# A change to a kernel

A Trainium2 kernel in raw Bass. Each change is traced through the code before it is run; then its result is given, and at the end why.

## The inputs

The reference program's inputs, by name, type and shape:

~~~text
L0_attn_hidden_states: float32 [1, 1024, 256]
L0_attn_in_proj_w: float32 [1024, 256]
L0_attn_conv_w: float32 [512, 1, 4]
L0_attn_conv_b: float32 [512]
L0_attn_x_proj_w: float32 [160, 512]
L0_attn_dt_proj_w: float32 [512, 128]
L0_attn_dt_proj_b: float32 [512]
L0_attn_A_log: float32 [512, 16]
L0_attn_D: float32 [512]
L0_attn_out_proj_w: float32 [256, 512]
L0_ffn_weight: float32 [256, 256]
L0_ffn_gate_w: float32 [8, 256]
L0_ffn_A_w: float32 [8, 16, 256]
L0_ffn_B_w: float32 [8, 256, 16]
L0_c: float32 [1, 256]
L0_wmod: float32 [256, 1536]
L1_attn_norm1_w: float32 [256]
L1_attn_wq: float32 [256, 128]
L1_attn_wk: float32 [256, 128]
L1_attn_wv: float32 [256, 256]
L1_attn_w_ig: float32 [256, 8]
L1_attn_b_ig: float32 [8]
L1_attn_w_fg: float32 [256, 8]
L1_attn_b_fg: float32 [8]
L1_attn_w_og: float32 [256, 256]
L1_attn_mh_w: float32 [256]
L1_attn_w_out: float32 [256, 256]
L1_attn_norm2_w: float32 [256]
L1_attn_w_gate: float32 [256, 1024]
L1_attn_w_up: float32 [256, 1024]
L1_attn_w_down: float32 [1024, 256]
L1_ffn_gate_w: float32 [16, 256]
L1_ffn_w1: bfloat16 [16, 176, 256]
L1_ffn_w2: bfloat16 [16, 256, 176]
L1_ffn_w3: bfloat16 [16, 176, 256]
L1_ffn_sw1: bfloat16 [352, 256]
L1_ffn_sw2: bfloat16 [256, 352]
L1_ffn_sw3: bfloat16 [352, 256]
L1_c: float32 [1, 256]
L1_wmod: float32 [256, 1536]
~~~

## The kernel

This version passes the check below. Parts that the changes do not touch are left out, as marked.

~~~python
from contextlib import ExitStack
import concourse.bass as bass
from concourse import mybir
P = 128
T = 1024
D = 256
KC = D // P
TC = T // P
HT = 512
NH = T // HT
HC = HT // P
E = 512
EC = E // P
NS = 16
TAPS = 4
R0 = 128
E0, RL = 8, 16
H, DV = 8, 32
QR = 32
HG = 2
VE = DV + 1
FF = 1024
FC = FF // P
E1 = 16
IC = 25
RC = 22
SC = IC - RC
QD = 32
WS = 64.0
LN_EPS, RMS_EPS = 1e-5, 1e-6
CAP = 15.0
ALU = mybir.AluOpType
ACT = mybir.ActivationFunctionType
AX_X = mybir.AxisListType.X
# ... lines 35 to 37 left out
def adaln_two_layers(nc, d, out):
    ctx = ExitStack()
    with ctx:
        def sem(name):
            return ctx.enter_context(nc.semaphore(name))
        def sbt(stack, name, shape, dt=F32):
            return stack.enter_context(nc.sbuf_tensor(name, shape, dt))
# ... lines 45 to 64 left out
        small0 = sbt(ctx, "small0", [P, EC, TAPS + 3])
# ... lines 66 to 87 left out
        wx = wmix[:, sizes[0]:sizes[0] + sizes[1]].rearrange("p (j r) -> p j r", j=EC)
        wdt = wmix[:, sizes[0] + sizes[1]:]
        wmod1 = wmix[:, 0:KC * 6 * D].rearrange("p (k n) -> p k n", k=KC)
        hc = sbt(mixer, "hc", [P, EC, T])
        gate = sbt(mixer, "gate", [P, EC, T])
        dt_ = sbt(mixer, "dt_", [P, EC, T])
# ... lines 94 to 165 left out
            dwh = sbt(moe, "dwh", [P, T], BF16)
            dwr = sbt(moe, "dwr", [P, T])
            sa_ = sbt(moe, "sa_", [P, 2, HT])
            gh1 = sbt(moe, "gh1", [P, 2, HT])
            g16 = sbt(moe, "g16", [P, 2, 2, HT], F16)
            xo = sbt(moe, "xo", [P, 2, D])
        layer1.close()
        ps = ctx.enter_context(nc.psum_tensor("ps", [P, 8, HT], F32))
        def banks(b, n, rows=P):
            return ps[0:rows, b:b + n, :].rearrange("p b f -> p (b f)")
        def over(ap, shape):
            return ap.broadcast_to(shape)
        ho_head = ks[:].rearrange("p c h n -> p (c h) n")
        ho_tok = ks[:].rearrange("p c h n -> p c (h n)")
        sq_tok = qT[:].rearrange("p g t -> p (g t)").rearrange("p (a n) -> p a n", n=DV)
        names = """ld_c ld_mod0 ld_mod ln_stat ld_x0 ld_x1 ld_const ld_win ld_mix ld_ffn0 ld_attn ld_gateup ld_moe
            ld_down c_silu c_wide mod_mm mod_col gate_raw tap0_done ld_mod1 zeroed ones_ready mod_raw sp_sub ln_var ln_sd ln_norm
            ln_T ln_h in_mm in_evac conv_done hc_ready x_mm dtr_ready bc_parts dt_mm sp_exp dt_ready u_rest u_ready
            aneg_ready bc_bcast bc_copied dA_ready dbu_done scan_done cmul_dve sum_done y_evac
            out_mm f0_mm soft_arg soft_exp f0_t f0_T f0_tT f0_lora sq_ready ss_mm rms_sd w_scaled v_sb o_sb rinv_ready
            g_scaled gu_used qbd_act qbd_dve qbd_pool q_mm k_mm q_sb k_sb v_mm z_in z_tanh z_exp z_ln lif_ready
            lif_T sp_rest sp_ln relu_done sp_w z_w v_ones rows_zero sg_ready enm_ready y_gated_a y_gated_b
            var_ready dwx_zero moe_prod row_parts row_tok tok_T rr_mm w_arg w_exp kT_T ks_ready state_mm
            state_done qg_mm qw_arg qw_exp qw_ready sbd_ready s_mm g_mm arg_ready arg_masked e_ready pr_ready
            intra_mm num_ready den_ready num_sq var_sd ho_ready ho_T hoT_ready wo_mm x1_ready sq2_ready ss2_mm
            rms2_sd gu_mm sil_ready gg_ready down_mm h_hi h_split z1_mm z1_exp dw_ready dw_T dw_parts up_mm
            moe_sil g_ready ghi_ready glo_ready acc_mm x_out stored act_step dve_step""".split()
        s = {n: sem(n) for n in names}
        block = ctx.enter_context(nc.Block())
        @block.sync
        def _(sp):
            def load(dst, name, signal):
                sp.dma_start(dst, d[name]).then_inc(s[signal], 16)
            xv = d["x"].rearrange("(c p) f -> p c f", p=P)
            sp.dma_start(x[:, 0:HC, :], xv[:, 0:HC, :]).then_inc(s["ld_x0"], 16)
            sp.dma_start(x[:, HC:TC, :], xv[:, HC:TC, :]).then_inc(s["ld_x1"], 16)
            load(ident[:], "ident", "ld_const")
            load(sel[:], "sel", "ld_const")
            load(rev[:], "rev", "ld_const")
            load(small1[:], "norm_w", "ld_const")
            load(win, "win", "ld_win")
            load(small0[:], "small0", "ld_mix")
            load(alog[:], "alog", "ld_mix")
            load(wx, "wx", "ld_mix")
            load(wdt, "wdt", "ld_mix")
            sp.dma_start(wmod0[:, :, 2 * D:], d["wmod"][0][:, :, 2 * D:]).then_inc(s["ld_mod"], 16)
            load(wo0[:], "wo0", "ld_ffn0")
            load(wf0[:], "wf0", "ld_ffn0")
            load(wlb[:], "wlb", "ld_ffn0")
            sp.wait_ge(s["in_mm"], 2 * EC)
            sp.dma_start(wmod1, d["wmod"][1]).then_inc(s["ld_mod1"], 16)
            sp.wait_ge(s["out_mm"], TC)
# ... lines 218 to 234 left out
        def _(pe):
            mm = nc.tensor.matmul
            def clear(b):
                return mm(ps[:, b, :], zero16[:, 0:P], zero16[:, :], start=True, stop=False)
            wmods = (wmod0, wmod1)
            def mod_columns(l, parts, b):
                for n in parts:
                    for f in range(KC):
                        for k in range(KC):
                            lo = (0, 1, 3, 4)[n] * D + f * P
                            last = mm(ps[:, b, n * KC + f:n * KC + f + 1], wmods[l][:, k, lo:lo + P],
                                      scs[:, l, k:k + 1], start=k == 0, stop=k == KC - 1)
                return last
            def mod_gates(l, b):
                for k in range(KC):
                    gates = wmods[l][:, k, :].rearrange("p (a b f) -> p a b f", a=2, b=3)[:, :, 2, :]
                    last = mm(ps[:, b, :], scb[:, l, k, :], gates, start=k == 0, stop=k == KC - 1)
                return last
            pe.wait_ge(s["ld_mod0"], 16)
            pe.wait_ge(s["c_silu"], 1)
            mod_columns(0, (0, 1), 7).then_inc(s["mod_mm"], 1)
            def ln_transposes(n, base):
                for th in range(NH):
                    pe.wait_ge(s["ln_norm"], TC * n + HC * (th + 1))
                    for k in range(KC):
                        for c in range(HC):
                            last = nc.tensor.transpose(ps[:, base + 2 * k + th, c * P:(c + 1) * P],
                                                       xn[:, th * HC + c, k * P:(k + 1) * P], ident[:])
                    last.then_inc(s["ln_T"], 1)
            pe.wait_ge(s["ld_const"], 64)
            pe.wait_ge(s["ones_ready"], 4)
            ln_transposes(0, 0)
            pe.wait_ge(s["ln_h"], 4)
            pe.wait_ge(s["ld_win"], 16)
            pe.wait_ge(s["mod_col"], 1)
            def in_proj(g, b):
                for th in range(NH):
                    for k in range(KC):
                        last = mm(ps[:, b + th, :], win[:, k, g * P:(g + 1) * P], hT[:, k, th * HT:(th + 1) * HT],
                                  start=k == 0, stop=k == KC - 1)
                last.then_inc(s["in_mm"], 1)
            for g, b in enumerate((4, 6, 0, 2)):
                in_proj(g, b)
            pe.wait_ge(s["in_evac"], EC)
            pe.wait_ge(s["ld_mix"], 64)
            for j in range(EC):
                pe.wait_ge(s["hc_ready"], j + 1)
                for th in range(NH):
                    rhs = hc[:, j, th * HT:(th + 1) * HT]
                    mm(ps[:, th, :], wx[:, j, 0:R0], rhs, start=j == 0, stop=j == EC - 1)
                    last = mm(ps[0:3 * QD, 2 + th, :], wx[:, j, R0:R0 + 3 * QD], rhs, start=j == 0, stop=j == EC - 1)
            last.then_inc(s["x_mm"], 1)
            pe.wait_ge(s["dtr_ready"], 1)
            for j, b in enumerate((4, 6, 0, 2)):
                if b == 2:
                    pe.wait_ge(s["bc_parts"], 1)
                for th in range(NH):
                    last = mm(ps[:, b + th, :], wdt[:, j * P:(j + 1) * P], dtr[:, th * HT:(th + 1) * HT],
                              start=True, stop=True)
                last.then_inc(s["dt_mm"], 1)
            pe.wait_ge(s["ld_mod"], 16)
            pe.wait_ge(s["relu_done"], 1)
            mod_columns(0, (2, 3), 4)
            pe.wait_ge(s["c_wide"], 1)
            mod_gates(0, 5).then_inc(s["mod_mm"], 1)
            for g, b in enumerate((6, 0, 2, 4)):
                if b == 4:
                    pe.wait_ge(s["gate_raw"], 1)
                else:
                    pe.wait_ge(s["relu_done"], g + 2)
                in_proj(EC + g, b)
            pe.wait_ge(s["bc_parts"], 1)
            pe.wait_ge(s["in_evac"], 2 * EC)
            for th in range(NH):
                def bcast(n, r, h):
                    toks = bcp[:, h * HT:(h + 1) * HT]
                    mm(ps[:, 4 + r % 2, :], sel[:, n, :], toks, start=True, stop=True)
                    mm(ps[:, 6 + r % 2, :], sel[:, n + NS, :], toks, start=True, stop=True)\
                        .then_inc(s["bc_bcast"], 1)
                def group(i, last_group):
                    for r in range(4):
                        n = 4 * i + r
                        it = NS * th + n
                        if not (last_group and th == NH - 1):
                            pe.wait_ge(s["bc_copied"], it + 3)
                            if last_group:
                                bcast(r, r, th + 1)
                            else:
                                bcast(n + 4, r, th)
                        pe.wait_ge(s["cmul_dve"], it + 1)
                        for j in range(EC):
                            last = mm(ps[:, j, :], ident[:], dA[:, r, j, :], start=False, stop=last_group and r == 3)
                        last.then_inc(s["sum_done"], 1)
                if th == 0:
                    for n in range(4):
                        if n >= 2:
                            pe.wait_ge(s["bc_copied"], n - 1)
                        bcast(n, n, 0)
                else:
                    pe.wait_ge(s["y_evac"], th)
                for j in range(EC):
# ... lines 336 to 340 left out
            for c in range(TC):
                if c == 0:
                    pe.wait_ge(s["y_gated_a"], 1)
                if c == HC:
                    pe.wait_ge(s["y_gated_b"], 1)
                for j in range(EC):
                    last = mm(ps[:, (4 + c) % 8, 0:D], hc[:, j, c * P:(c + 1) * P], wo0[:, j, :],
                              start=j == 0, stop=j == EC - 1)
                last.then_inc(s["out_mm"], 1)
# ... lines 350 to 376 left out
            def values_and_gates(c):
                b = 2 * (c % 3)
                if c >= 3:
                    pe.wait_ge(s["v_sb"], c - 2)
                    pe.wait_ge(s["o_sb"], c - 2)
                for k in range(KC):
                    mm(ps[:, b, 0:D + 2 * H], hT[:, k, c * P:(c + 1) * P], wvif[:, k, :], start=k == 0, stop=k == KC - 1)
                for k in range(KC):
                    last = mm(ps[:, b + 1, 0:D], hT[:, k, c * P:(c + 1) * P], wog[:, k, :], start=k == 0, stop=k == KC - 1)
                last.then_inc(s["v_mm"], 1)
            def project(w, g, b):
                for th in range(NH):
                    for k in range(KC):
                        last = mm(ps[:, b + th, :], w[:, k, g * P:(g + 1) * P],
                                  hT[:, k, th * HT:(th + 1) * HT], start=k == 0, stop=k == KC - 1)
                return last
            pe.wait_ge(s["gate_raw"], 2)
            for c in range(3):
                values_and_gates(c)
# ... lines 396 to 411 left out
            for a in range(2):
                for t in range(TC):
                    last = nc.tensor.transpose(ps[0:3 * QD, 4 * (1 - a) + t // HC, (t % HC) * P:(t % HC + 1) * P],
                                               lif[:, a, t, :], ident[:])
            last.then_inc(s["lif_T"], 1)
            project(wq, 1, 6).then_inc(s["q_mm"], 1)
            pe.wait_ge(s["row_tok"], 1)
# ... lines 419 to 456 left out
            def g_rows(c):
                if c:
                    pe.wait_ge(s["arg_ready"], c)
                for h in range(H):
                    last = mm(ps[:, 4 + h // 4, (h % 4) * P:(h % 4 + 1) * P], sel[:, h, :], gp[:, c * P:(c + 1) * P],
                              start=True, stop=True)
                last.then_inc(s["g_mm"], 1)
            def scores(c):
                if c >= 2:
                    pe.wait_ge(s["pr_ready"], c - 1)
                for g in range(HG):
                    last = mm(ps[:, 2 * (c % 2) + g, :], kT[:, g, c * P:(c + 1) * P],
                              qbd[:, g, c].rearrange("p r t -> p (r t)"), start=True, stop=True)
                last.then_inc(s["s_mm"], 1)
# ... lines 471 to 538 left out
            def down_first(c):
                clear(c)
                for k in range(KC):
                    mm(ps[:, c, k * P:(k + 1) * P], x1T[:, k, c * P:(c + 1) * P], ident[:], start=False, stop=False)
                for f in range(FC - 1):
                    mm(ps[:, c, 0:D], gg[:, f, c * P:(c + 1) * P], wd[:, f, :], start=False, stop=False)
            def down_last(c):
                mm(ps[:, c, 0:D], gg[:, FC - 1, c * P:(c + 1) * P], wd[:, FC - 1, :], start=False, stop=True)\
                    .then_inc(s["down_mm"], 1)
# ... lines 548 to 564 left out
            def up(ic, r, th, shared):
                half = slice(th * HT, (th + 1) * HT)
                for w, b in ((w1, 2), (w3, 4)):
                    for k in range(KC):
                        for part in range(2):
                            last = mm(ps[:, b + r, :], w[:, k, bass.ts(ic, P)], h16[:, part, k, half],
                                      start=(k == 0 and part == 0), stop=(k == KC - 1 and part == 1))
                if not shared:
                    last = mm(ps[:, 6 + r, :], selx[:, ic, :], dwp[:, half], start=True, stop=True)
                last.then_inc(s["up_mm"], 1)
            def down(m, ic, r, last_one):
                pe.wait_ge(s["glo_ready"], m + 1)
                for c in range(HC):
                    for part in range(2):
                        last = mm(ps[:, c // 2, (c % 2) * D:(c % 2 + 1) * D], g16[:, r, part, c * P:(c + 1) * P],
                                  w2[:, ic, :], start=False, stop=last_one and c % 2 == 1 and part == 1)
                last.then_inc(s["acc_mm"], 1)
# ... lines 582 to 618 left out
        def _(act):
            A = nc.scalar.activation
            step = [0]
            def then(ins):
                step[0] += 1
                ins.then_inc(s["act_step"], 1)
                act.wait_ge(s["act_step"], step[0])
            act.dma_start(cs[:], d["c"]).then_inc(s["ld_c"], 16)
            act.dma_start(wmod0[:, :, 0:2 * D], d["wmod"][0][:, :, 0:2 * D]).then_inc(s["ld_mod0"], 16)
            act.wait_ge(s["ld_c"], 16)
            A(scs[:], cs[:], ACT.Silu).then_inc(s["c_silu"], 1)
            def layernorm(n, layer, shift, scale, base):
                for th in range(NH):
                    chunks = slice(th * HC, (th + 1) * HC)
                    act.wait_ge(s["ln_var"], NH * n + th + 1)
                    A(sd[:, chunks], mv[:, chunks, 1], ACT.Sqrt, bias=eps[:, 1:2]).then_inc(s["ln_sd"], 1)
                for th in range(NH):
                    act.wait_ge(s["ln_T"], NH * n + th + 1)
                    if n in (0, 2):
                        act.wait_ge(s["mod_col"], 1 + n // 2)
                    for k in range(KC):
                        A(hT[:, k, th * HT:(th + 1) * HT], ps[:, base + 2 * k + th, :], ACT.Identity,
                          bias=modc[:, layer, shift, k:k + 1], scale=modc[:, layer, scale, k:k + 1])\
                            .then_inc(s["ln_h"], 1)
            act.wait_ge(s["ones_ready"], 4)
            layernorm(0, 0, 0, 1, 0)
            act.wait_ge(s["zeroed"], 3)
            act.wait_ge(s["ld_mix"], 64)
            def hc_silu(j):
                act.wait_ge(s["conv_done"], j + 1)
                A(hc[:, j, :], cv[:, j, :], ACT.Silu).then_inc(s["hc_ready"], 1)
            for g, b in enumerate((4, 6, 0, 2)):
                act.wait_ge(s["in_mm"], g + 1)
                A(hpad[:, g, TAPS - 1:], banks(b, 2), ACT.Copy).then_inc(s["in_evac"], 1)
                act.wait_ge(s["in_evac"], g + 1)
                A(cv[:, g, :], hpad[:, g, 0:T], ACT.Identity, scale=small0[:, g, 0:1], bias=small0[:, g, 4:5])\
                    .then_inc(s["tap0_done"], 1)
                if g:
                    hc_silu(g - 1)
            hc_silu(EC - 1)
            act.wait_ge(s["ld_mix"], 64)
            then(A(alog[:], alog[:], ACT.Exp))
            nc.scalar.mul(aneg[:], alog[:], -1.0).then_inc(s["aneg_ready"], 1)
            act.wait_ge(s["x_mm"], 1)
            A(dtr[:], banks(0, 2), ACT.Copy).then_inc(s["dtr_ready"], 1)
            for j, b in enumerate((4, 6, 0, 2)):
                act.wait_ge(s["dt_mm"], j + 1)
                A(cv[:, j, :], banks(b, 2), ACT.Abs, bias=small0[:, j, 5:6])
                A(dt_[:, j, :], banks(b, 2), ACT.Relu, bias=small0[:, j, 5:6]).then_inc(s["relu_done"], 1)
            act.wait_ge(s["relu_done"], EC)
            for j in range(EC):
                A(cv[:, j, :], cv[:, j, :], ACT.Exp, scale=-1.0).then_inc(s["sp_exp"], 1)
                act.wait_ge(s["sp_exp"], j + 1)
                A(hpad[:, j, 0:T], cv[:, j, :], ACT.Identity, bias=ones[:, 0:1]).then_inc(s["sp_w"], 1)
            for j in range(EC):
                act.wait_ge(s["sp_rest"], j + 1)
                A(hpad[:, j, 0:T], hpad[:, j, 0:T], ACT.Ln).then_inc(s["sp_ln"], 1)
            for g, b in enumerate((6, 0, 2, 4)):
                act.wait_ge(s["in_mm"], EC + g + 1)
                A(gate[:, g, :], banks(b, 2), ACT.Silu).then_inc(s["in_evac"], 1)
            act.wait_ge(s["dt_ready"], EC)
            act.wait_ge(s["aneg_ready"], 1)
            for th in range(NH):
                half = slice(th * HT, (th + 1) * HT)
                def copy_bc(it, r, first):
                    act.wait_ge(s["bc_bcast"], it + 1)
                    if not first:
                        act.wait_ge(s["cmul_dve"], it - 3)
                    A(bsb[:, r % 4, :], ps[:, 4 + r % 2, :], ACT.Copy)
                    A(csb[:, r % 4, :], ps[:, 6 + r % 2, :], ACT.Copy).then_inc(s["bc_copied"], 1)
                def group(i, first, last_group):
                    for r in range(4):
                        it = NS * th + 4 * i + r
                        if not first:
                            act.wait_ge(s["sum_done"], it - 3)
                        for j in range(EC):
                            last = A(dA[:, r, j, :], dt_[:, j, half], ACT.Exp, scale=aneg[:, 4 * i + r, j:j + 1])
                        last.then_inc(s["dA_ready"], 1)
                        if not (last_group and r >= 2 and th == NH - 1):
                            copy_bc(it + 2, r + 2, first and r < 2)
                if th == 0:
                    for n in range(2):
                        copy_bc(n, n, True)
                    group(0, True, False)
                with act.Fori(1 if th == 0 else 0, NS // 4 - 1) as i:
                    group(i, False, False)
                group(NS // 4 - 1, False, True)
# ... lines 706 to 708 left out
            act.wait_ge(s["f0_T"], 1)
            A(ffn0_tT, banks(0, 2), ACT.Copy).then_inc(s["f0_tT"], 1)
            layernorm(2, 1, 0, 1, 4)
            act.wait_ge(s["ln_h"], 12)
            for k in range(KC):
                A(sq[:, k, :], hT[:, k, :], ACT.Square).then_inc(s["sq_ready"], 1)
            act.wait_ge(s["ss_mm"], 1)
            A(rinv[:, 0], ps[:, 6, 0:TC], ACT.Sqrt, scale=1.0 / D, bias=eps[:, 0:1]).then_inc(s["rms_sd"], 1)
            act.wait_ge(s["rinv_ready"], 1)
            for c in range(TC):
# ... lines 719 to 723 left out
            A(lw[:, 0], zt[:, :, H:2 * H], ACT.Exp, scale=-CAP).then_inc(s["z_exp"], 1)
            act.wait_ge(s["z_w"], 1)
            A(lw[:, 2], lw[:, 1], ACT.Ln).then_inc(s["z_ln"], 1)
            for g in range(HG):
                act.wait_ge(s["q_mm"], g + 1)
                nc.scalar.mul(qT[:, g, :], banks((2, 6)[g], 2), 0.25).then_inc(s["q_sb"], 1)
            act.wait_ge(s["tok_T"], 1)
            A(agt[:, 2].rearrange("p c h -> p (c h)"), ps[:, 2, 2 * TC * H:3 * TC * H], ACT.Exp, scale=-1.0)\
                .then_inc(s["enm_ready"], 1)
            act.wait_ge(s["q_sb"], HG)
            act.wait_ge(s["v_ones"], 3)
            for g, r in ((0, 2), (0, 3), (1, 2), (1, 3)):
                rows = slice(QD * r, QD * (r + 1))
# ... lines 737 to 744 left out
            def head_squares(th):
                heads = slice(th * HC * H, (th + 1) * HC * H)
                act.wait_ge(s["den_ready"], th + 1)
                A(sq_tok[:, heads], ho_head[:, heads], ACT.Square).then_inc(s["num_sq"], 1)
            def sums_out(c):
                act.wait_ge(s["intra_mm"], c + 1)
                A(num[:, c].rearrange("p h v -> p (h v)"), ps[:, 6 + c % 2, 0:H * VE], ACT.Copy).then_inc(s["num_ready"], 1)
# ... lines 752 to 760 left out
            def head_root(th):
                heads = slice(th * HC, (th + 1) * HC)
                act.wait_ge(s["var_ready"], th + 1)
                A(nden[:, 2, heads], nden[:, 1, heads], ACT.Sqrt, scale=1.0 / DV, bias=eps[:, 0:1]).then_inc(s["var_sd"], 1)
            def hoT_out(th):
                act.wait_ge(s["ho_T"], th + 1)
                for k in range(KC):
                    A(hoT[:, k, th * HT:(th + 1) * HT], ps[:, 2 * k + th, :], ACT.Copy).then_inc(s["hoT_ready"], 1)
# ... lines 769 to 778 left out
            act.wait_ge(s["ss2_mm"], 1)
            A(sd2[:, 0, :], banks(4, 2), ACT.Sqrt, scale=1.0 / D, bias=eps[:, 0:1]).then_inc(s["rms2_sd"], 1)
            for f in range(FC):
                act.wait_ge(s["g_scaled"], f + 1)
                A(sil[:, f % 2, :], sil[:, f % 2, :], ACT.Silu).then_inc(s["sil_ready"], 1)
            layernorm(3, 1, 2, 3, 0)
            act.wait_ge(s["z1_mm"], 1)
            A(ga_[:].rearrange("p c e -> p (c e)"), ps[:, 0, 0:TC * E1], ACT.Exp, scale=-1.0).then_inc(s["z1_exp"], 1)
            for th in range(NH):
                def silu(ic, r, first):
                    m = IC * th + ic
                    act.wait_ge(s["up_mm"], m + 1)
                    if not first:
                        act.wait_ge(s["g_ready"], m - 1)
                    A(sa_[:, r, :], ps[:, 2 + r, :], ACT.Silu).then_inc(s["moe_sil"], 1)
                if th == 0:
                    silu(0, 0, True)
                    silu(1, 1, True)
                with act.Fori(1 if th == 0 else 0, IC // 2) as i:
                    for j in range(2):
                        silu(2 * i + j, (th + j) % 2, False)
                silu(IC - 1, th, False)
        @block.gpsimd
        def _(pool):
            tt = nc.gpsimd.tensor_tensor
            nc.gpsimd.memset(ones[:], 1.0).then_inc(s["ones_ready"], 1)
            nc.gpsimd.memset(zero16[:], 0.0).then_inc(s["ones_ready"], 1)
            nc.gpsimd.memset(eps[:, 0:1], RMS_EPS).then_inc(s["ones_ready"], 1)
            nc.gpsimd.memset(eps[:, 1:2], LN_EPS).then_inc(s["ones_ready"], 1)
            nc.gpsimd.memset(hpad[:, :, 0:TAPS - 1], 0.0).then_inc(s["zeroed"], 1)
            pool.wait_ge(s["zeroed"], 1)
            nc.gpsimd.memset(bcp[3 * QD:P, :], 0.0).then_inc(s["zeroed"], 1)
            pool.wait_ge(s["zeroed"], 2)
            nc.gpsimd.memset(carry[:], 0.0).then_inc(s["zeroed"], 1)
            pool.wait_ge(s["zeroed"], 3)
            for j in range(2):
                pool.wait_ge(s["dt_ready"], j + 1)
                tt(u[:, j, :], dt_[:, j, :], hc[:, j, :], ALU.mult).then_inc(s["u_ready"], 1)
            pool.wait_ge(s["dt_ready"], EC)
            pool.wait_ge(s["u_ready"], 2)
            pool.wait_ge(s["u_rest"], 2)
            def dbu(it, r, th, first):
                pool.wait_ge(s["bc_copied"], it + 1)
                if not first:
                    pool.wait_ge(s["cmul_dve"], it - 3)
                tt(pb[:, r], u[:, :, th * HT:(th + 1) * HT], over(bsb[:, r, :].unsqueeze(1), [P, EC, HT]), ALU.mult)\
                    .then_inc(s["dbu_done"], 1)
            for r in range(4):
                dbu(r, r, 0, True)
            with pool.Fori(1, NS // 4) as i:
                for r in range(4):
                    dbu(4 * i + r, r, 0, False)
            with pool.Fori(0, NS // 4) as i:
                for r in range(4):
                    dbu(4 * i + r + NS, r, 1, False)
            pool.wait_ge(s["y_evac"], 1)
            tt(hc[:, :, 0:HT], hc[:, :, 0:HT], gate[:, :, 0:HT], ALU.mult).then_inc(s["y_gated_a"], 1)
            pool.wait_ge(s["out_mm"], TC)
            nc.gpsimd.memset(vext[:, :, :, DV:VE], 1.0).then_inc(s["v_ones"], 1)
            pool.wait_ge(s["v_ones"], 1)
            nc.gpsimd.memset(gp[3 * QD:P, :], 0.0).then_inc(s["v_ones"], 1)
            pool.wait_ge(s["v_ones"], 2)
            nc.gpsimd.memset(qbd[:], 0.0).then_inc(s["v_ones"], 1)
            pool.wait_ge(s["v_ones"], 3)
            nc.gpsimd.memset(sbd[:], 0.0).then_inc(s["v_ones"], 1)
            pool.wait_ge(s["v_ones"], 4)
            nc.gpsimd.memset(lif[:], 0.0).then_inc(s["rows_zero"], 1)
            pool.wait_ge(s["rows_zero"], 1)
            nc.gpsimd.memset(rowM[0:3 * QD, :], 0.0).then_inc(s["rows_zero"], 1)
            pool.wait_ge(s["rows_zero"], 2)
            pool.wait_ge(s["ld_attn"], 7 * 16)
            for k in range(KC):
# ... lines 851 to 865 left out
            pool.wait_ge(s["ld_attn"], 7 * 16)
            tt(sg[:], sg[:], over(mhw[:].unsqueeze(1), [P, TC, D]), ALU.mult).then_inc(s["sg_ready"], 1)
            for c in range(TC):
                pool.wait_ge(s["arg_ready"], c + 1)
# ... lines 870 to 878 left out
            for th in range(NH):
                def low_part(ic, r):
                    m = IC * th + ic
                    pool.wait_ge(s["ghi_ready"], m + 1)
                    tt(g16[:, r, 1, :], gh1[:, r, :], g16[:, r, 0, :], ALU.subtract).then_inc(s["glo_ready"], 1)
                with pool.Fori(0, IC // 2) as i:
                    for j in range(2):
# ... lines 886 to 888 left out
        def _(dve):
            V = nc.vector
            step = [0]
            def then(ins):
                step[0] += 1
                ins.then_inc(s["dve_step"], 1)
                dve.wait_ge(s["dve_step"], step[0])
            dve.wait_ge(s["c_silu"], 1)
            V.tensor_copy(scb[:], over(scs[:].unsqueeze(3), [P, 2, KC, P])).then_inc(s["c_wide"], 1)
            def ln_stats(n, th):
                if n == 0:
                    dve.wait_ge(s[f"ld_x{th}"], 16)
                for c in range(th * HC, (th + 1) * HC):
                    V.bn_stats(st[:, c, :], x[:, c, :]).then_inc(s["ln_stat"], 1)
                for c in range(th * HC, (th + 1) * HC):
                    dve.wait_ge(s["ln_stat"], TC * n + c + 1)
                    last = V.bn_aggr(mv[:, c, :], st[:, c, :])
                last.then_inc(s["ln_var"], 1)
            def ln_norm(n, th):
                chunks = slice(th * HC, (th + 1) * HC)
                dve.wait_ge(s["ln_sd"], NH * n + th + 1)
                then(V.reciprocal(rs[:, chunks], sd[:, chunks]))
                for c in range(th * HC, (th + 1) * HC):
                    V.tensor_scalar(xn[:, c, :], x[:, c, :], mv[:, c, 0:1], rs[:, c:c + 1], ALU.subtract, ALU.mult)\
                        .then_inc(s["ln_norm"], 1)
            def update_and_layernorm(n, ready, psum, g):
                for c in range(0, TC, 2):
                    ready(c)
                    then(V.tensor_tensor(tmpx[:], psum(c), over(g.unsqueeze(1), [P, 2, D]), ALU.mult))
                    then(V.tensor_tensor(x[:, c:c + 2, :], x[:, c:c + 2, :], tmpx[:], ALU.add))
                    if c == HC - 2:
                        ln_stats(n, 0)
                    if c == HC:
                        ln_norm(n, 0)
                ln_stats(n, 1)
                ln_norm(n, 1)
# ... lines 925 to 930 left out
            dve.wait_ge(s["mod_raw"], 1)
            V.tensor_scalar(modc[:, 0, 1, :], modc[:, 0, 1, :], 1.0, None, ALU.add).then_inc(s["mod_col"], 1)
            dve.wait_ge(s["ld_mix"], 64)
            dve.wait_ge(s["zeroed"], 3)
            for j in range(EC):
                dve.wait_ge(s["tap0_done"], j + 1)
                w = small0[:, j, :]
                for k in range(1, TAPS):
                    last = V.scalar_tensor_tensor(cv[:, j, :], hpad[:, j, k:k + T], w[:, k:k + 1], cv[:, j, :],
                                                  ALU.mult, ALU.add)
                    if k < TAPS - 1:
                        then(last)
                last.then_inc(s["conv_done"], 1)
            def mods_out(l, parts, columns, gates):
                lo, hi = parts
                V.tensor_copy(gbc[:, l], ps[:, gates, :].rearrange("p (a f) -> p a f", a=2))
                then(V.tensor_copy(modc[:, l, lo:hi].rearrange("p n f -> p (n f)"), ps[:, columns, lo * KC:hi * KC]))
                for n in range(lo + 1, hi, 2):
                    last = V.tensor_scalar(modc[:, l, n, :], modc[:, l, n, :], 1.0, None, ALU.add)
                last.then_inc(s["gate_raw"], 1)
            def clamp_gates(l):
                g = gbc[:, l]
                then(V.scalar_tensor_tensor(gt1[:], g, -1.0, g, ALU.mult, ALU.max))
                V.tensor_scalar(gt1[:], gt1[:], 0.25, None, ALU.max)
                then(V.tensor_scalar(gt2[:], g, 0.0, 2.0, ALU.is_ge, ALU.mult))
                then(V.scalar_tensor_tensor(g, gt2[:], -1.0, gt1[:], ALU.add, ALU.mult))
            def three_parts(dst, src, high, rest, done):
                a, b, c = (slice(QD * q, QD * (q + 1)) for q in range(3))
                then(V.tensor_copy(high[0:3 * QD], src))
                V.tensor_copy(dst[a], high[a])
                then(V.tensor_tensor(rest[0:3 * QD], src, high[0:3 * QD], ALU.subtract))
                V.tensor_copy(dst[b], rest[b])
                then(V.tensor_copy(high[c], rest[c]))
                V.tensor_tensor(dst[c], rest[c], high[c], ALU.subtract).then_inc(done, 1)
            dve.wait_ge(s["x_mm"], 1)
            three_parts(bcp, banks(2, 2, 3 * QD), bch, bcr, s["bc_parts"])
            dve.wait_ge(s["mod_mm"], 2)
            mods_out(0, (2, 4), 4, 5)
            dve.wait_ge(s["gate_raw"], 1)
            clamp_gates(0)
            for j in range(EC):
                dve.wait_ge(s["sp_w"], j + 1)
                V.scalar_tensor_tensor(cv[:, j, :], hpad[:, j, 0:T], -1.0, cv[:, j, :], ALU.add, ALU.subtract)\
                    .then_inc(s["sp_rest"], 1)
                dve.wait_ge(s["sp_rest"], j + 1)
                V.tensor_tensor(dt_[:, j, :], dt_[:, j, :], cv[:, j, :], ALU.subtract).then_inc(s["sp_sub"], 1)
            for j in range(EC):
                dve.wait_ge(s["sp_sub"], j + 1)
                dve.wait_ge(s["sp_ln"], j + 1)
                V.tensor_tensor(dt_[:, j, :], dt_[:, j, :], hpad[:, j, 0:T], ALU.add).then_inc(s["dt_ready"], 1)
            dve.wait_ge(s["dt_ready"], EC)
            for j in range(2, EC):
                V.tensor_tensor(u[:, j, :], dt_[:, j, :], hc[:, j, :], ALU.mult).then_inc(s["u_rest"], 1)
            def y_out(th):
                half = slice(th * HT, (th + 1) * HT)
                dve.wait_ge(s["sum_done"], NS * (th + 1))
                for j in range(EC):
                    last = V.scalar_tensor_tensor(hc[:, j, half], hc[:, j, half], small0[:, j, 6:7], ps[:, j, :],
                                                  ALU.mult, ALU.add)
                last.then_inc(s["y_evac"], 1)
            def scan_first(n, r, th):
                start = 0.0 if th == 0 else carry[:, n, 0:1]
                dve.wait_ge(s["dA_ready"], NS * th + n + 1)
                dve.wait_ge(s["dbu_done"], NS * th + n + 1)
                V.tensor_tensor_scan(pb[:, r, 0, :], dA[:, r, 0, :], pb[:, r, 0, :], start, ALU.mult, ALU.add)
            def scan_rest(n, r, th):
                for j in range(1, EC):
                    start = 0.0 if th == 0 else carry[:, n, j:j + 1]
                    last = V.tensor_tensor_scan(pb[:, r, j, :], dA[:, r, j, :], pb[:, r, j, :], start, ALU.mult, ALU.add)
                last.then_inc(s["scan_done"], 1)
            def scan_step(n, r, th, next_th):
                m = 0 if next_th != th else n + 1
                if next_th < NH:
                    scan_first(m, (r + 1) % 4, next_th)
                dve.wait_ge(s["scan_done"], NS * th + n + 1)
                if th == 0:
                    V.tensor_copy(carry[:, n, :], pb[:, r, :, HT - 1])
                if next_th < NH:
                    scan_rest(m, (r + 1) % 4, next_th)
                dve.wait_ge(s["bc_copied"], NS * th + n + 1)
                V.tensor_tensor(dA[:, r], pb[:, r], over(csb[:, r, :].unsqueeze(1), [P, EC, HT]), ALU.mult)\
                    .then_inc(s["cmul_dve"], 1)
            scan_first(0, 0, 0)
            scan_rest(0, 0, 0)
            for th in range(NH):
                if th:
                    scan_step(0, 0, th, th)
                    y_out(th - 1)
                    for r in range(1, 4):
                        scan_step(r, r, th, th)
                with dve.Fori(1 if th else 0, NS // 4 - 1) as i:
                    for r in range(4):
                        scan_step(4 * i + r, r, th, th)
# ... lines 1024 to 1026 left out
            dve.wait_ge(s["y_evac"], NH)
            V.tensor_tensor(hc[:, :, HT:T], hc[:, :, HT:T], gate[:, :, HT:T], ALU.mult).then_inc(s["y_gated_b"], 1)
            def out_ready(c):
                dve.wait_ge(s["out_mm"], c + 2)
# ... lines 1031 to 1034 left out
                def wide(a):
                    return over(a.unsqueeze(2), [P, TC, e])
# ... lines 1037 to 1056 left out
            then(V.tensor_reduce(gr[:, 0], v, AX_X, ALU.max))
            V.tensor_tensor(v, v, over(gr[:, 0].unsqueeze(2), [P, TC, E0]), ALU.subtract).then_inc(s["soft_arg"], 1)
            dve.wait_ge(s["soft_exp"], 1)
            then(V.tensor_reduce(gr[:, 1], ga_[:, :, 0:E0], AX_X, ALU.add))
# ... lines 1061 to 1070 left out
            def lora_ready(c):
                dve.wait_ge(s["f0_lora"], c + 2)
# ... lines 1073 to 1075 left out
            mods_out(1, (0, 4), 2, 3)
            dve.wait_ge(s["gate_raw"], 2)
            dve.sem_inc(s["mod_col"], 1)
            clamp_gates(1)
# ... lines 1080 to 1090 left out
            dve.wait_ge(s["k_mm"], 1)
            V.tensor_copy(kT[:, 0, :], banks(4, 2)).then_inc(s["k_sb"], 1)
            dve.wait_ge(s["rows_zero"], 2)
            dve.wait_ge(s["z_tanh"], 1)
            for q in range(3):
                V.tensor_scalar(lif[:, 1, :, QD * q:QD * q + H], zt[:, :, 0:H], CAP, None, ALU.mult)
            dve.wait_ge(s["z_exp"], 1)
            V.tensor_scalar(lw[:, 1], lw[:, 0], 1.0, None, ALU.add).then_inc(s["z_w"], 1)
            dve.wait_ge(s["z_w"], 1)
            then(V.tensor_scalar(lw[:, 3], lw[:, 1], -1.0, None, ALU.add))
            then(V.tensor_tensor(lw[:, 3], lw[:, 0], lw[:, 3], ALU.subtract))
# ... lines 1102 to 1108 left out
            dve.wait_ge(s["k_mm"], 2)
            V.tensor_copy(kT[:, 1, :], banks(0, 2)).then_inc(s["k_sb"], 1)
            dve.wait_ge(s["lif_T"], 1)
            R3 = slice(0, 3 * QD)
            then(V.tensor_tensor_scan(rowF[R3, :], banks(4, 2, 3 * QD), rowM[R3, :], 0.0, ALU.add, ALU.add))
            then(V.tensor_tensor(rowA[R3, :], banks(0, 2, 3 * QD), rowF[R3, :], ALU.subtract))
            then(V.tensor_tensor_scan(rowG[R3, :], rowA[R3, :], rowA[R3, :], -1e30, ALU.max, ALU.max))
            V.tensor_tensor(rowM[R3, :], rowF[R3, :], rowG[R3, :], ALU.add).then_inc(s["row_tok"], 1)
            dve.wait_ge(s["row_tok"], 1)
            three_parts(gp, rowG[R3, :], gh, rowF, s["row_parts"])
            dve.wait_ge(s["tok_T"], 1)
            dve.wait_ge(s["enm_ready"], 1)
            V.tensor_copy(agt[:, 0:2].rearrange("p a c h -> p (a c h)"), ps[:, 2, 0:2 * TC * H])
            dve.wait_ge(s["rr_mm"], 1)
# ... lines 1123 to 1125 left out
            V.tensor_tensor(wkt[:], agt[:, 0], ends, ALU.subtract)
            V.tensor_tensor(dec[:, :, 1:], rrow[:, :, 0:TC - 1], rrow[:, :, 1:], ALU.subtract).then_inc(s["w_arg"], 1)
            for g in range(HG):
                dve.wait_ge(s["qg_mm"], g + 1)
# ... lines 1130 to 1147 left out
            for c in range(TC - 1):
# ... lines 1149 to 1158 left out
                dve.wait_ge(s["state_done"], c + 1)
            dve.wait_ge(s["v_ones"], 4)
            for r in range(4):
                rows = slice(QD * r, QD * (r + 1))
                last = V.tensor_copy(sbd[rows, :, :, r, :], states[rows])
            last.then_inc(s["sbd_ready"], 1)
            def exponent(c):
                dve.wait_ge(s["g_mm"], c + 1)
                if c >= 2:
                    dve.wait_ge(s["pr_ready"], c - 1)
                V.tensor_tensor(arg[:, c % 2], over(agt[:, 0, c, :].unsqueeze(2), [P, H, P]),
                                banks(4, 2).rearrange("p (h t) -> p h t", h=H), ALU.subtract)\
                    .then_inc(s["arg_ready"], 1)
            nv = num[:].rearrange("p c h v -> p (c h) v")
            flat = [nden[:, a].rearrange("p c h -> p (c h)") for a in range(3)]
            def normalised(th):
                cs_ = slice(th * HC, (th + 1) * HC)
                heads = slice(th * HC * H, (th + 1) * HC * H)
                own = over(rinv[:, 1, cs_].unsqueeze(2), [P, HC, H])
                dve.wait_ge(s["num_ready"], HC * (th + 1))
                den = num[:, cs_, :, DV]
                then(V.scalar_tensor_tensor(nden[:, 0, cs_], den, -1.0, den, ALU.mult, ALU.max))
                then(V.tensor_tensor(nden[:, 0, cs_], nden[:, 0, cs_], own, ALU.mult))
                then(V.tensor_tensor(nden[:, 0, cs_], nden[:, 0, cs_], agt[:, 2, cs_], ALU.max))
                then(V.reciprocal(nden[:, 1, cs_], nden[:, 0, cs_]))
                then(V.tensor_tensor(nden[:, 1, cs_], nden[:, 1, cs_], own, ALU.mult))
                V.tensor_tensor(ho_head[:, heads], nv[:, heads, 0:DV], over(flat[1][:, heads].unsqueeze(2), [P, HC * H, DV]),
                                ALU.mult).then_inc(s["den_ready"], 1)
            def head_sums(th):
                heads = slice(th * HC * H, (th + 1) * HC * H)
                dve.wait_ge(s["num_sq"], th + 1)
                V.tensor_reduce(flat[1][:, heads], sq_tok[:, heads], AX_X, ALU.add).then_inc(s["var_ready"], 1)
            def head_outputs(th):
                heads = slice(th * HC * H, (th + 1) * HC * H)
                toks = slice(th * HC, (th + 1) * HC)
                dve.wait_ge(s["var_sd"], th + 1)
                then(V.reciprocal(flat[0][:, heads], flat[2][:, heads]))
                then(V.tensor_tensor(ho_head[:, heads], ho_head[:, heads],
                                     over(flat[0][:, heads].unsqueeze(2), [P, HC * H, DV]), ALU.mult))
                V.tensor_tensor(ho_tok[:, toks], ho_tok[:, toks], sg[:, toks], ALU.mult).then_inc(s["ho_ready"], 1)
            dve.wait_ge(s["sg_ready"], 1)
            dve.wait_ge(s["enm_ready"], 1)
            dve.wait_ge(s["qbd_act"], 4)
            dve.wait_ge(s["qbd_pool"], 2)
            exponent(0)
            for c in range(TC):
                if c + 1 < TC:
                    exponent(c + 1)
                dve.wait_ge(s["e_ready"], c + 1)
                dve.wait_ge(s["s_mm"], c + 1)
                if c >= 2:
                    dve.wait_ge(s["intra_mm"], c - 1)
                V.scalar_tensor_tensor(pr[:, c % 2].rearrange("p h t -> p (h t)"), banks(2 * (c % 2), 2),
                                       rinv[:, 1, c:c + 1], arg[:, c % 2].rearrange("p h t -> p (h t)"),
                                       ALU.mult, ALU.mult).then_inc(s["pr_ready"], 1)
                if c == TC - 2:
                    normalised(0)
            head_sums(0)
            head_outputs(0)
            normalised(1)
            head_sums(1)
            head_outputs(1)
            for th in range(NH):
                half = slice(th * HT, (th + 1) * HT)
                for m in range(KC):
                    dve.wait_ge(s["wo_mm"], KC * th + m + 1)
                    V.tensor_tensor(x1T[:, m, half], hT[:, m, half], ps[:, 4 + 2 * m + th, :], ALU.add)\
                        .then_inc(s["x1_ready"], 1)
            dve.wait_ge(s["rms2_sd"], 1)
            then(V.reciprocal(sd2[:, 1], sd2[:, 0]))
            for f in range(FC):
                b = 4 * (f % 2)
                dve.wait_ge(s["gu_mm"], f + 1)
                V.tensor_tensor(sil[:, f % 2, :], banks(b, 2), sd2[:, 1], ALU.mult).then_inc(s["g_scaled"], 1)
                dve.wait_ge(s["sil_ready"], f + 1)
                V.tensor_tensor(gg[:, f, :], sil[:, f % 2, :], banks(b + 2, 2), ALU.mult).then_inc(s["gu_used"], 1)
                dve.wait_ge(s["gu_used"], f + 1)
                V.tensor_tensor(gg[:, f, :], gg[:, f, :], sd2[:, 1], ALU.mult).then_inc(s["gg_ready"], 1)
            def down_ready(c):
                dve.wait_ge(s["down_mm"], c + 2)
            update_and_layernorm(3, down_ready, lambda c: ps[:, c:c + 2, 0:D], gbc[:, 1, 0, :])
# ... lines 1240 to 1242 left out
            dve.wait_ge(s["h_hi"], 1)
            V.tensor_tensor(h16[:, 1], hT[:], h16[:, 0], ALU.subtract).then_inc(s["h_split"], 1)
            dve.wait_ge(s["z1_exp"], 1)
            then(V.tensor_scalar(gl[:], ga_[:], 1.0, None, ALU.add))
            then(V.reciprocal(gl[:], gl[:]))
            top2(gl[:], E1, 1.0)
# ... lines 1249 to 1253 left out
            def high_part(m, r, first):
                dve.wait_ge(s["g_ready"], m + 1)
                if not first:
                    dve.wait_ge(s["acc_mm"], m - 1)
                V.tensor_copy(g16[:, r, 0, :], gh1[:, r, :]).then_inc(s["ghi_ready"], 1)
            def gated_shared(m, first):
                r = m % 2
                dve.wait_ge(s["moe_sil"], m + 1)
                if not first:
                    dve.wait_ge(s["glo_ready"], m - 1)
                V.scalar_tensor_tensor(gh1[:, r, :], sa_[:, r, :], 1.0 / WS, ps[:, 4 + r, :], ALU.mult, ALU.mult)\
                    .then_inc(s["g_ready"], 1)
                high_part(m, r, first)
            def gated(th, ic, r):
                m = IC * th + SC + ic
                dve.wait_ge(s["moe_sil"], m + 1)
                V.tensor_tensor(sa_[:, r, :], sa_[:, r, :], ps[:, 4 + r, :], ALU.mult).then_inc(s["moe_prod"], 1)
                dve.wait_ge(s["moe_prod"], RC * th + ic + 1)
                dve.wait_ge(s["glo_ready"], m - 1)
                V.tensor_tensor(gh1[:, r, :], sa_[:, r, :], ps[:, 6 + r, :], ALU.mult).then_inc(s["g_ready"], 1)
                high_part(m, r, False)
# ... lines 1275 to 1293 left out
def program(nc, arrays):
    d = {}
    for name, a in arrays.items():
        t = nc.dram_tensor(f"in_{name}_dram", a.shape, mybir.dt.from_np(a.dtype), kind="ExternalInput").ap()
        d[name] = t
    out = nc.dram_tensor("out_0_dram", (T, D), F32, kind="ExternalOutput").ap()
    adaln_two_layers(nc, d, out)
def _rows(w):
    import numpy as np
    return np.ascontiguousarray(w.reshape(-1, 128, w.shape[1]).transpose(1, 0, 2))
def _heads_apart(w):
    import numpy as np
    o = np.zeros((w.shape[0], 8, 32), w.dtype)
    o[:, :, :16] = w.reshape(w.shape[0], 8, 16)
    return o.reshape(w.shape[0], 256)
# ... lines 1309 to 1315 left out
    cols = lambda v: v.reshape(-1, 128).T
# ... lines 1317 to 1344 left out
    def all_rows(routed, shared):
        m = cat([routed.reshape(-1, D), shared], 0)
        return cat([m, np.zeros((IC * P - m.shape[0], D), m.dtype)], 0)
# ... lines 1348 to 1365 left out
~~~

## The check

Each version is built for the chip and then run in the instruction-level simulator with its race detector on. The run must end, and the outputs must be finite and agree with the reference within bounds. A version can fail by a data race, a semaphore race, a deadlock, NaN or inf, wrong values, a read of memory that it has not written, or a refusal by the build. The simulator fills memory that was never written with NaN and refuses most reads of bytes that still belong to an earlier tile.

## Change 1, to the kernel above

~~~diff
--- before.py
+++ after.py
@@ -184,7 +184,7 @@
             aneg_ready bc_bcast bc_copied dA_ready dbu_done scan_done cmul_dve sum_done y_evac
             out_mm f0_mm soft_arg soft_exp f0_t f0_T f0_tT f0_lora sq_ready ss_mm rms_sd w_scaled v_sb o_sb rinv_ready
             g_scaled gu_used qbd_act qbd_dve qbd_pool q_mm k_mm q_sb k_sb v_mm z_in z_tanh z_exp z_ln lif_ready
-            lif_T sp_rest sp_ln relu_done sp_w z_w v_ones rows_zero sg_ready enm_ready y_gated_a y_gated_b
+            lif_T sp_rest sp_ln relu_done abs_done bc_mm sp_w z_w v_ones rows_zero sg_ready enm_ready y_gated_a y_gated_b
             var_ready dwx_zero moe_prod row_parts row_tok tok_T rr_mm w_arg w_exp kT_T ks_ready state_mm
             state_done qg_mm qw_arg qw_exp qw_ready sbd_ready s_mm g_mm arg_ready arg_masked e_ready pr_ready
             intra_mm num_ready den_ready num_sq var_sd ho_ready ho_T hoT_ready wo_mm x1_ready sq2_ready ss2_mm
@@ -275,17 +275,31 @@
                 last.then_inc(s["in_mm"], 1)
             for g, b in enumerate((4, 6, 0, 2)):
                 in_proj(g, b)
+            pe.wait_ge(s["in_evac"], 1)
+            in_proj(EC, 4)
+            def x_proj(j, b, cols):
+                for th in range(NH):
+                    last = mm(ps[0:cols.stop - cols.start, b + th, :], wx[:, j, cols], hc[:, j, th * HT:(th + 1) * HT],
+                              start=j == 0, stop=j == EC - 1)
+                return last
+            rank, bc = slice(0, R0), slice(R0, R0 + 3 * QD)
             pe.wait_ge(s["in_evac"], EC)
             pe.wait_ge(s["ld_mix"], 64)
-            for j in range(EC):
+            for j in range(2):
                 pe.wait_ge(s["hc_ready"], j + 1)
-                for th in range(NH):
-                    rhs = hc[:, j, th * HT:(th + 1) * HT]
-                    mm(ps[:, th, :], wx[:, j, 0:R0], rhs, start=j == 0, stop=j == EC - 1)
-                    last = mm(ps[0:3 * QD, 2 + th, :], wx[:, j, R0:R0 + 3 * QD], rhs, start=j == 0, stop=j == EC - 1)
+                x_proj(j, 0, rank)
+                x_proj(j, 2, bc)
+            for j in range(2, EC):
+                pe.wait_ge(s["hc_ready"], j + 1)
+                last = x_proj(j, 0, rank)
             last.then_inc(s["x_mm"], 1)
+            for j in range(2, EC):
+                last = x_proj(j, 2, bc)
+            last.then_inc(s["bc_mm"], 1)
             pe.wait_ge(s["dtr_ready"], 1)
             for j, b in enumerate((4, 6, 0, 2)):
+                if b == 4:
+                    pe.wait_ge(s["in_evac"], EC + 1)
                 if b == 2:
                     pe.wait_ge(s["bc_parts"], 1)
                 for th in range(NH):
@@ -297,14 +311,12 @@
             mod_columns(0, (2, 3), 4)
             pe.wait_ge(s["c_wide"], 1)
             mod_gates(0, 5).then_inc(s["mod_mm"], 1)
-            for g, b in enumerate((6, 0, 2, 4)):
-                if b == 4:
-                    pe.wait_ge(s["gate_raw"], 1)
-                else:
-                    pe.wait_ge(s["relu_done"], g + 2)
+            for g, b in ((1, 6), (2, 0), (3, 2)):
+                pe.wait_ge(s["relu_done"], g + 1)
                 in_proj(EC + g, b)
             pe.wait_ge(s["bc_parts"], 1)
             pe.wait_ge(s["in_evac"], 2 * EC)
+            pe.wait_ge(s["gate_raw"], 1)
             for th in range(NH):
                 def bcast(n, r, h):
                     toks = bcp[:, h * HT:(h + 1) * HT]
@@ -655,6 +667,8 @@
                     .then_inc(s["tap0_done"], 1)
                 if g:
                     hc_silu(g - 1)
+            act.wait_ge(s["in_mm"], EC + 1)
+            A(gate[:, 0, :], banks(4, 2), ACT.Silu).then_inc(s["in_evac"], 1)
             hc_silu(EC - 1)
             act.wait_ge(s["ld_mix"], 64)
             then(A(alog[:], alog[:], ACT.Exp))
@@ -663,9 +677,8 @@
             A(dtr[:], banks(0, 2), ACT.Copy).then_inc(s["dtr_ready"], 1)
             for j, b in enumerate((4, 6, 0, 2)):
                 act.wait_ge(s["dt_mm"], j + 1)
-                A(cv[:, j, :], banks(b, 2), ACT.Abs, bias=small0[:, j, 5:6])
-                A(dt_[:, j, :], banks(b, 2), ACT.Relu, bias=small0[:, j, 5:6]).then_inc(s["relu_done"], 1)
-            act.wait_ge(s["relu_done"], EC)
+                A(cv[:, j, :], banks(b, 2), ACT.Abs, bias=small0[:, j, 5:6]).then_inc(s["abs_done"], 1)
+            act.wait_ge(s["abs_done"], EC)
             for j in range(EC):
                 A(cv[:, j, :], cv[:, j, :], ACT.Exp, scale=-1.0).then_inc(s["sp_exp"], 1)
                 act.wait_ge(s["sp_exp"], j + 1)
@@ -673,7 +686,7 @@
             for j in range(EC):
                 act.wait_ge(s["sp_rest"], j + 1)
                 A(hpad[:, j, 0:T], hpad[:, j, 0:T], ACT.Ln).then_inc(s["sp_ln"], 1)
-            for g, b in enumerate((6, 0, 2, 4)):
+            for g, b in ((1, 6), (2, 0), (3, 2)):
                 act.wait_ge(s["in_mm"], EC + g + 1)
                 A(gate[:, g, :], banks(b, 2), ACT.Silu).then_inc(s["in_evac"], 1)
             act.wait_ge(s["dt_ready"], EC)
@@ -811,6 +824,9 @@
             pool.wait_ge(s["zeroed"], 2)
             nc.gpsimd.memset(carry[:], 0.0).then_inc(s["zeroed"], 1)
             pool.wait_ge(s["zeroed"], 3)
+            for j in range(EC):
+                pool.wait_ge(s["sp_rest"], j + 1)
+                tt(dt_[:, j, :], dt_[:, j, :], cv[:, j, :], ALU.subtract).then_inc(s["sp_sub"], 1)
             for j in range(2):
                 pool.wait_ge(s["dt_ready"], j + 1)
                 tt(u[:, j, :], dt_[:, j, :], hc[:, j, :], ALU.mult).then_inc(s["u_ready"], 1)
@@ -962,18 +978,20 @@
                 V.tensor_copy(dst[b], rest[b])
                 then(V.tensor_copy(high[c], rest[c]))
                 V.tensor_tensor(dst[c], rest[c], high[c], ALU.subtract).then_inc(done, 1)
-            dve.wait_ge(s["x_mm"], 1)
+            dve.wait_ge(s["bc_mm"], 1)
             three_parts(bcp, banks(2, 2, 3 * QD), bch, bcr, s["bc_parts"])
+            for j, b in enumerate((4, 6, 0, 2)):
+                dve.wait_ge(s["abs_done"], j + 1)
+                V.tensor_scalar(dt_[:, j, :], banks(b, 2), small0[:, j, 5:6], 0.0, ALU.add, ALU.max)\
+                    .then_inc(s["relu_done"], 1)
+            for j in range(EC):
+                dve.wait_ge(s["sp_w"], j + 1)
+                V.scalar_tensor_tensor(cv[:, j, :], hpad[:, j, 0:T], -1.0, cv[:, j, :], ALU.add, ALU.subtract)\
+                    .then_inc(s["sp_rest"], 1)
             dve.wait_ge(s["mod_mm"], 2)
             mods_out(0, (2, 4), 4, 5)
             dve.wait_ge(s["gate_raw"], 1)
             clamp_gates(0)
-            for j in range(EC):
-                dve.wait_ge(s["sp_w"], j + 1)
-                V.scalar_tensor_tensor(cv[:, j, :], hpad[:, j, 0:T], -1.0, cv[:, j, :], ALU.add, ALU.subtract)\
-                    .then_inc(s["sp_rest"], 1)
-                dve.wait_ge(s["sp_rest"], j + 1)
-                V.tensor_tensor(dt_[:, j, :], dt_[:, j, :], cv[:, j, :], ALU.subtract).then_inc(s["sp_sub"], 1)
             for j in range(EC):
                 dve.wait_ge(s["sp_sub"], j + 1)
                 dve.wait_ge(s["sp_ln"], j + 1)
@@ -1214,8 +1232,8 @@
                 if c == TC - 2:
                     normalised(0)
             head_sums(0)
+            normalised(1)
             head_outputs(0)
-            normalised(1)
             head_sums(1)
             head_outputs(1)
             for th in range(NH):
~~~

### Trace

1. The hunks in order.
   - Semaphore list: adds `abs_done` and `bc_mm`.
   - PE projections: `in_proj(EC, 4)` moves up into banks 4-5. The x projection is split into rank (banks 0-1) and bc (banks 2-3). A wait `in_evac >= EC + 1` precedes the dt matmul into bank 4.
   - PE gates: only g=1..3 remain, on banks 6, 0, 2. The `gate_raw` wait moves to before the scan.
   - ACT: Silu of gate 0 comes before `hc_silu(EC - 1)`; Relu is removed; Abs increments `abs_done`; the gate loop is shortened.
   - Pool: takes the subtract `dt_ - cv` and increments `sp_sub`.
   - DVE: waits on `bc_mm`; does the relu as `tensor_scalar` from PSUM; moves the `sp_rest` loop ahead of `mods_out`; drops its own subtract.
   - DVE heads: `normalised(1)` goes before `head_outputs(0)`.

2. Semaphore count. The name rows hold 13, 15, 14, 9, 15, 15, 12, 12, 12, 12, 13 and 9 names, so 151 before and 153 after, against the 256 on the core, of which some are reserved. No buffer is added.

3. Early gate projection. `pe.wait_ge(s["in_evac"], 1)` precedes `in_proj(EC, 4)`. Are banks 4-5 free? ACT's first `A(hpad[:, g, TAPS - 1:], banks(b, 2), ACT.Copy)` has b=4 and makes `in_evac` 1, so they have been read. `in_mm` becomes 5. ACT waits `in_mm >= EC + 1` = 5, after `in_evac` 4, then writes `gate[:, 0, :]` and makes it 5. PE issues that projection before its wait for `in_evac` 4, so no cycle arises. The inputs `win` and `hT` were awaited before the first projection. `gate` is a separate tensor of its own; a view of it in the omitted declarations cannot be seen.

4. Do the `in_evac` and `in_mm` counts still serve their other waiters? `in_evac` runs 1 to 4 for hpad, 5 for gate 0, then 6 to 8, all from ACT. Inside the copy loop ACT waits g+1 = 1..4, all before the fifth. Later projections make `in_mm` 6, 7, 8, and ACT waits `EC + g + 1` = 6, 7, 8. The sync load of `wmod1` waits for 8, which still comes after every matmul that reads `win`, `wx` or `wdt`; the Trainium skill's TensorE page says matmuls complete in program order.

5. X projection. For j=0,1 rank and bc are issued; for j=2,3 rank, then `x_mm`; for j=2,3 bc, then `bc_mm`. Each of banks 0, 1, 2, 3 has one group with start at j=0 and stop at j=3, and no two groups share a bank. Slice widths are 128 and 96. While ACT copies banks 0-1 into `dtr`, PE may still write banks 2-3: different banks, no collision. DVE now waits `bc_mm` before `three_parts`, and thus reads complete sums. All four `hc_ready` waits precede the late bc matmuls.

6. Bank reuse by the dt matmuls. j=0, b=4: `in_evac` 5 says gate 0 has been read. j=1, b=6: `in_evac` 4 covers the hpad copy. j=2, b=0: `dtr_ready` covers ACT's read. j=3, b=2: `bc_parts` covers DVE's read. DVE reaches `bc_parts` before its first `abs_done` wait, so dt_mm 4 cannot depend on a later DVE instruction.

7. Abs and relu read the same bank from two engines; can they collide? ACT's Abs on b=4 carries `.then_inc(s["abs_done"], 1)`, and DVE waits `abs_done >= j + 1` before its read. At j=1 ACT may be in bank 6 while DVE is in bank 4; at j=3 banks 2 and 0 or an earlier pair. No bank is shared. The operand form has one PSUM tensor, an SBUF `[P, 1]` scalar from `small0` (DVE awaited `ld_mix` 64) and an immediate; the arithmetic max(dt + bias, 0) equals Relu with bias.

8. PE then overwrites those banks. `relu_done >= 1` guards mod columns and gates in 4 and 5. `relu_done >= g + 1` gives 2 for bank 6, 3 for bank 0, 4 for bank 2, matching relu j=1, 2, 3. Each relu follows its Abs, so both readers are done.

9. Removed `gate_raw` wait in the gate loop: who protects banks 4-5 from the first `bcast`? The projections between use 6-7, 0-1, 2-3, and `pe.wait_ge(s["gate_raw"], 1)` now stands before the scan. `gate_raw` is on the last instruction of `mods_out`, behind its copies from banks 5 and 4 on the FIFO queue. ACT's gates 1 to 3 free 6, 0 and 2 through `in_evac` 8.

10. Softplus chain. ACT waits `abs_done >= EC` before Exp reads `cv`, replacing the removed wait on relu for exactly the data it needs. Each `sp_w` admits DVE's `cv` update; `sp_rest` then admits ACT's Ln and Pool's subtract. Does Pool see relu's `dt_`? Its wait is on `sp_rest`, not `relu_done`. All four relus stand earlier on DVE than the first `sp_rest`, and the Trainium skill's PSUM page calls VectorE's queue strict FIFO with increments on completion, so `sp_rest` 1 follows relu 4.

11. Pool and the return to DVE. Pool operands are SBUF only. `sp_sub` has one producer now; DVE waits `sp_sub` and `sp_ln` per j before adding, and Pool's u waits `dt_ready` after. Before the new loop Pool does only memsets that depend on nothing later. DVE passes `sp_rest` 4 before it waits `mod_mm` 2; PE needs `relu_done` 1, `ld_mod` and `c_wide` for that, all available. ACT's gates need `in_mm` 6..8, which need `relu_done` 2..4 behind those waits on PE. No cycle.

12. Head reorder. `normalised(1)` touches chunks 4..7 of `nden` and heads 32..63 of `ho_head`; `head_outputs(0)` touches chunks 0..3 and heads 0..31, so no bytes are exchanged. It now waits `num_ready` 8 before `ho_ready` 1. Could ACT withhold `sums_out(7)` until `ho_ready` 1, through `hoT_out(0)`? ACT's call order and PE's tail are omitted, so that order cannot be checked. The printed `sums_out(7)` itself needs only `intra_mm` 8, fed by `pr_ready` 8, which DVE issues earlier. `head_root(0)` needs `head_sums(0)`, still ahead.

13. Weighing. Every moved bank has a wait on its last reader, and each count matches its waiter. The riskiest new access is Pool's read of `dt_`, closed by `sp_rest` behind the relus on DVE's queue. The unseen ACT order around `sums_out(7)` leaves a small chance of a hang. The forecast is that the version passes.

Verdict before the run: it passes the check (chance of passing: 88 in 100).

### Result

The version passed the check.

## Why change 1 passed

A near version failed with a data race:

~~~text
PsumBankConflict: PSUM bank conflict (core 0): DVE READ(ps) and the earlier Activation READ(ps) both use PSUM bank 4, partitions 0-31, and nothing orders them: the earlier instruction is Activation instruction #26 and engine DVE is only synchronized with Activation instructions through #25.
Prior Instruction I-1784 : ACT Activation wait:S[dt_mm]>=1 out=[dt.float32@cv_set:[[4096, 128], [1, 1024]]] in=[dt.float32@ps_set+2048:[[4096, 128], [1, 1024]], dt.float32@small0_set+5:[[28, 128], [1, 1]], 1, 0] func=ActivationFunctionType.Abs  update:S[abs_done]++1
[cut]
~~~

From that version to this one:

~~~diff
--- before.py
+++ after.py
@@ -308,5 +308,4 @@
                 last.then_inc(s["dt_mm"], 1)
             pe.wait_ge(s["ld_mod"], 16)
-            pe.wait_ge(s["abs_done"], 1)
             pe.wait_ge(s["relu_done"], 1)
             mod_columns(0, (2, 3), 4)
@@ -314,5 +313,4 @@
             mod_gates(0, 5).then_inc(s["mod_mm"], 1)
             for g, b in ((1, 6), (2, 0), (3, 2)):
-                pe.wait_ge(s["abs_done"], g + 1)
                 pe.wait_ge(s["relu_done"], g + 1)
                 in_proj(EC + g, b)
@@ -984,5 +982,5 @@
             three_parts(bcp, banks(2, 2, 3 * QD), bch, bcr, s["bc_parts"])
             for j, b in enumerate((4, 6, 0, 2)):
-                dve.wait_ge(s["dt_mm"], j + 1)
+                dve.wait_ge(s["abs_done"], j + 1)
                 V.tensor_scalar(dt_[:, j, :], banks(b, 2), small0[:, j, 5:6], 0.0, ALU.add, ALU.max)\
                     .then_inc(s["relu_done"], 1)
~~~

The riskiest place is the split of Abs and relu. In the passing kernel before the change, ACT ran both on one queue, so one engine alone read each dt bank pair. Now ACT reads `banks(b, 2)` for Abs and DVE reads the same pair for the relu. The line that keeps them apart is `dve.wait_ge(s["abs_done"], j + 1)`, met by `.then_inc(s["abs_done"], 1)` on the Abs.

The near version waited there on `dt_mm`. That count says only that PE has written the banks, and it frees both readers at once. Its message names the pair: DVE's read of `ps` and Activation #26, I-1784, the Abs waiting on `S[dt_mm]>=1`, in bank 4. DVE was ordered only through Activation #25, likely the `dtr` copy that PE awaited through `dtr_ready`.

The deciding rule stands in the message and in the Trainium skill's PSUM page: two engines may not use one bank and quadrant at once, reads against reads included. The page measures it on trn2 as error 1004 with wrong data; the near version on a chip is not run.

Because each relu now follows its Abs, `relu_done` alone tells PE that both readers have finished.

The trace in hindsight. Step 7 decided it: it asked whether two engines could read one bank and closed that with `abs_done >= j + 1`. Step 8 drew the right consequence, thresholds 2, 3 and 4 for banks 6, 0 and 2. The 151 and 153 semaphore names recount correctly. 

Step 13 ranked Pool's read of `dt_` as the riskiest new access; the near run instead failed at the pair of step 7. Step 12 left open ACT's omitted order around `sums_out(7)`; the pass shows that no hang arises there in the simulator. Step 3's doubt about a view of `gate` rested on omitted declarations; the pass shows no fault from it in the simulator.

To carry over. When one of two PSUM reads moves to another engine, check that the second reader waits on the first reader's completion, not merely on the matmul that feeds both, since two reads of one bank and quadrant also collide.
